# Vision tower with involution tokeniser, retention and top-k routed feed-forward layer

A Trainium2 kernel in raw Bass, and a series of changes to it. Each change is traced through the code, then its result is given.

The kernel takes eight images as four pairs and walks each pair through an involution tokeniser, a chunked retention layer and a top-k routed feed-forward layer, overlapping the next pair's early stages with the current pair's late ones. The tensor engine runs convolutions, transposes and products into the PSUM tensors `pa`, `pv`, `pt` and `ps`; the scalar engine evacuates many of their results and applies ReLU, GELU and squares; the vector and Pool engines do masks, norms, rotations, residuals and the router's digit search. Each engine has one hand-written instruction stream. Buffers such as `y_raw`, `patch`, `hid`, `V` and `QKT` are rings of two to four slots. Order between engines comes only from semaphores: `at(j, per_pair, n)` turns a pair and a step into a running count, one above the steps done, and producers increment after an instruction completes.

## The inputs

The reference program's inputs, by name, type and shape:

~~~text
x: float32 [8, 64, 64, 64]
cls_tok: float32 [1, 1, 64]
L0_tok_conv1_w: float32 [16, 64]
L0_tok_conv1_b: float32 [16]
L0_tok_bn_gamma: float32 [16]
L0_tok_bn_beta: float32 [16]
L0_tok_bn_mean: float32 [16]
L0_tok_bn_var: float32 [16]
L0_tok_conv2_w: float32 [9, 16]
L0_tok_conv2_b: float32 [9]
L0_attn_W_Q: float32 [64, 64]
L0_attn_W_K: float32 [64, 64]
L0_attn_W_V: float32 [64, 64]
L0_ffn_attention_mask: float32 [8, 1, 1, 1024]
L0_ffn_wr: float32 [64, 1]
L0_ffn_br: float32 [1]
L0_ffn_w1: float32 [64, 256]
L0_ffn_b1: float32 [256]
L0_ffn_w2: float32 [256, 64]
L0_ffn_b2: float32 [64]
~~~

## The kernel

This version passes the check below. Parts that the changes do not touch are left out, as marked.

~~~python
from contextlib import ExitStack
import concourse.bass as bass
import numpy as np
from concourse import mybir
B, C, H, W = 8, 64, 64, 64
NPAIR = B // 2
CR = C // 4
TAPS = 9
SEQ = C * H + 1
D = W
CH = C * H // 128
HID = 4 * D
GAMMA = 0.96875
SCALE_BASE = 512.0
EPS = 1e-5
TOPK = max(1, int(0.5 * SEQ)) - 1
HS, WS = 5, 16
WB = W // WS
NG = -(-H // HS)
PR, PC = HS + 2, WS + 2
YROW = CR + 1
ROWS_PER_CONV = 512 // W
NCONV = H // ROWS_PER_CONV
NSLOT = CH // 2
NFILL = CH // 4
NQ = CH // 2
NB = HID // 64
LQ, CQ = 4, CH // 4
LR, CP = 8, CH // 8
COLS = CH + 1
VRING, QRING, PRING = 4, 3, 8
CONST = {}
# ... lines 33 to 41 left out
NCONST = _layout()
def small_constants():
# ... lines 44 to 75 left out
    put("rep", TAPS, np.tile(np.eye(TAPS), 3))
# ... lines 77 to 88 left out
    put("digits", 128, np.tile(np.arange(1.0, 4.0), (128, 2)))
# ... lines 90 to 105 left out
def vit_tower(nc, x, cls_tok, conv1_w, conv1_b, bn_gamma, bn_beta, bn_mean, bn_var, conv2_w, conv2_b,
# ... lines 107 to 109 left out
    ALU, ACT, AX = mybir.AluOpType, mybir.ActivationFunctionType, mybir.AxisListType
    with ExitStack() as ctx:
        def sb(name, shape, dt=fp32):
            return ctx.enter_context(nc.sbuf_tensor(name, shape, dt))
        def sem(name):
            return ctx.enter_context(nc.semaphore(name))
        h_dram = nc.dram_tensor("h_scratch", [B, C * H * W], fp32, kind="Internal").ap()
# ... lines 117 to 140 left out
        gen_w = sb("gen_w", [128, 2, 3, PR * PC])
        ones_b = sb("ones_b", [128, 128], bf16)
        tri_b = sb("tri_b", [128, 128], bf16)
        half = sb("half", [128, 2 * CQ])
        xblk = sb("xblk", [128, WB, H + 2, PC])
        scores = sb("scores", [128, 2, 512])
        y_raw = scores
        y3 = sb("y3", [128, H, W])
        patch = sb("patch", [128, 2, WB, 128])
        taps = sb("taps", [128, 2, 2, HS, W])
        strip = sb("strip", [128, 4, HS, W])
        X = sb("X", [128, 2, CH, D])
        xn = sb("xn", [128, CH, 2, D])
        base = sb("base", [128, 2, CH, D])
        yraw = sb("yraw", [128, 2, CH, D])
        xT = sb("xT", [128, CH, 128])
        sq = sb("sq", [128, CH, D])
# ... lines 158 to 161 left out
        def piece(a, r):
            return a[:, :, CP * r:CP * r + CP, :]
# ... lines 164 to 175 left out
        V = sb("V", [128, VRING, 2, 128])
        QKT = sb("QKT", [128, QRING, 2, 2, 128])
        RT = scores[:, :, :].rearrange("p r (u c n) -> p r u c n", u=2, c=2)
        P = sb("P", [128, PRING, 2, D])
# ... lines 180 to 203 left out
        pa = ctx.enter_context(nc.psum_tensor("pa", [128, 2, 512], fp32))
        pv = ctx.enter_context(nc.psum_tensor("pv", [128, 512], fp32))
        pt = ctx.enter_context(nc.psum_tensor("pt", [128, 512], fp32))
        ps = ctx.enter_context(nc.psum_tensor("ps", [128, 4, 512], fp32))
# ... lines 208 to 236 left out
        def at(j, per_pair, n):
            reg, add = j
            return reg * per_pair + (1 + max(n + add * per_pair, 0)) if not isinstance(reg, int) \
                else 1 + max((reg + add) * per_pair + n, 0)
        def is_last(j):
            return isinstance(j[0], int) and j[0] == NPAIR - 1
# ... lines 243 to 245 left out
        def pair(j):
            return j[0] + j[1]
        def rows(g):
            return min(HS, H - HS * g)
        N_SETUP_LOADS = 16 * 17
        N_CONV_LOADS = 16 * 9
        NDIG = 8
        NREQ = 2 * NDIG + 2
        SUM_STRIPS = (1, 2, 4, 6)
        FIRST_ASKING = NG - 6
        TWICE, LATE = 9, 4
        LATE_FILLS = {1: 4, 2: 5, 5: 6, 6: 7}
        NEARLY = 6
        NCHAIN = 103
        NORMS = 2 * LQ
        NSTORED = 16 * (2 * LQ + 2)
# ... lines 262 to 329 left out
            def first():
                store_strips((0, 0))
                load_tokens((0, 0))
            def ffn(j, more):
                if more:
                    load_tokens((j[0], j[1] + 1))
                store_result(j)
            def retention(j):
                if not isinstance(j[0], int):
                    load_image((j[0], j[1] + 1))
# ... lines 340 to 342 left out
        def _(pool):
            def centre(j, kind, q):
                m = LQ * kind + q
                pool.wait_ge(s_mean, at(j, NORMS, m + 1))
                pool.wait_ge(s_xt, at(j, 2 * NFILL, NFILL * (kind - 1) + NFILL // LQ * (q + 1)))
                if kind == 0:
                    pool.wait_ge(s_w, at(j, LQ, 0))
                nc.gpsimd.tensor_tensor(quarter(xn, q), quarter(X, q), each_feature(stat(q, 1)),
                                        ALU.subtract).then_inc(s_cent, 1)
            def root(j, kind, q):
                pool.wait_ge(s_var, at(j, NORMS, LQ * kind + q + 1))
                nc.gpsimd.tensor_tensor(st[:, q, 4, :], st[:, q, 3, :], half[:, 0:2 * CQ], ALU.pow).then_inc(s_rstd, 1)
            def normalise(j, kind, q):
                pool.wait_ge(s_rstd, at(j, NORMS, LQ * kind + q + 1))
                nc.gpsimd.tensor_tensor(quarter(xn, q), quarter(xn, q), each_feature(stat(q, 4)),
                                        ALU.mult).then_inc(s_norm, 1)
# ... lines 359 to 364 left out
            def base_quarter(j, q):
                pool.wait_ge(s_norm, at(j, NORMS, LQ + q + 1))
                pool.wait_ge(s_fin, at(j, LR, 0))
                nc.gpsimd.tensor_tensor(quarter(base, q), quarter(X, q), quarter(xn, q), ALU.add).then_inc(s_base, 1)
            def add_terms(j, t):
                pool.wait_ge(s_rot, at(j, NSLOT, t + 1))
# ... lines 371 to 373 left out
                nc.gpsimd.tensor_tensor(o[:, :, 0, :], a[:, :, 0, :], b[:, :, 0, :], ALU.subtract)
                nc.gpsimd.tensor_tensor(o[:, :, 1, :], a[:, :, 1, :], b[:, :, 1, :], ALU.add).then_inc(s_qk, 1)
            def bias(j, r):
                pool.wait_ge(s_yev, at(j, NQ, NQ // LR * (r + 1)))
                nc.gpsimd.tensor_tensor(piece(yraw, r), piece(yraw, r),
                                        b2t[:, :].unsqueeze(1).unsqueeze(1).broadcast_to([128, 2, CP, D]),
                                        ALU.add).then_inc(s_yb, 1)
            for s in counting:
                pool.sem_inc(s, 1)
            pool.sem_inc(s_x, 16)
            for border in (xblk[:, :, 0, :], xblk[:, :, H + 1, :],
                           xblk[:, 0, 1:H + 1, 0:1], xblk[:, WB - 1, 1:H + 1, PC - 1:PC]):
                nc.gpsimd.memset(border, 0.0).then_inc(s_pad, 1)
            nc.gpsimd.memset(w1_bd[:, :, :, :], 0.0).then_inc(s_memz, 1)
            nc.gpsimd.memset(w2_bd[:, :, :, :], 0.0).then_inc(s_memz, 1)
            nc.gpsimd.memset(half[:, :], -0.5).then_inc(s_memz, 1)
            nc.gpsimd.memset(c2rep[:, :], 0.0).then_inc(s_memz, 1)
            pool.wait_ge(s_memz, 4)
            pool.wait_ge(s_setup, 5)
            nc.gpsimd.tensor_tensor(bns[:, 1:2], bns[:, 0:1], half[:, 0:1], ALU.pow).then_inc(s_setup, 1)
            def first():
                for n in (16, 30):
                    pool.wait_ge(s_setup, n)
                    nc.gpsimd.tensor_tensor(cst1[:, 3:4], cst1[:, 2:3], half[0:1, 0:1], ALU.pow).then_inc(s_setup, 1)
                centre((0, 0), 0, 0)
                centre((0, 0), 0, 1)
                for q in range(LQ):
                    root((0, 0), 0, q)
                add_terms((0, 0), 0)
# ... lines 403 to 421 left out
            def involution(j):
                jn = (j[0], j[1] - 1)
                router_product(jn, 0)
                root(jn, 1, 2)
                router_product(jn, 1)
                normalise(jn, 1, 2)
                router_product(jn, 2)
                for q in range(LQ - 1):
                    base_quarter(jn, q)
                root(jn, 1, 3)
                normalise(jn, 1, 3)
                router_product(jn, 3)
                base_quarter(jn, 3)
            def ffn(j, more):
                nx = (j[0], j[1] + 1)
                if more:
                    for q in (0, 1, 2):
                        centre(nx, 0, q)
                    root(nx, 0, 0)
                    normalise(nx, 0, 0)
                    for q in (1, 2, 3):
                        root(nx, 0, q)
                        normalise(nx, 0, q)
                for r in range(LR):
                    if more and r == LR - 1:
                        add_terms(nx, 0)
                    bias(j, r)
            walk(pool, first, retention, involution, ffn)
        @block.scalar
        def _(act):
            def cut_image(j, n, b):
                if b == 0:
                    act.wait_ge(s_app, at(j, NG, 0))
                    if n == 0 and isinstance(j[0], int):
                        act.wait_ge(s_x_first, 16)
                    else:
                        act.wait_ge(s_x, at(j, 32, 16 * (n + 1)))
                r0 = 1 + H // 2 * n
                first_col, last_col = max(WS * b - 1, 0), min(WS * b + WS + 1, W)
                d0 = first_col - (WS * b - 1)
                src = yraw[:, 0, :, :] if n == 1 and isinstance(j[0], int) else sq
                last = nc.scalar.activation(xblk[:, b, r0:r0 + H // 2, d0:d0 + last_col - first_col],
                                            src[:, :, first_col:last_col], ACT.Copy)
                if b == WB - 1:
                    last.then_inc(s_blk, 1)
            def relus(j, ns=range(NCONV)):
                for n in ns:
                    act.wait_ge(s_conv, at(j, NCONV, n + 1))
                    act.wait_ge(s_y3, at(j, NCONV, n - 1))
                    if n < 2 and not isinstance(j[0], int):
                        act.wait_ge(s_o, at((j[0], j[1] - 1), NSLOT, NSLOT - 1 + n))
                    nc.scalar.activation(y_raw[:, n % 2, :], pa[:, n % 2, :], ACT.Relu,
                                         bias=bns[:, 3:4], scale=bns[:, 2:3]).then_inc(s_yraw, 1)
            def involution(j, norm2=True):
                if norm2:
                    relus(j)
                for g in range(NG + 1):
                    if norm2 and g == 2:
                        square((j[0], j[1] - 1), 1, 3)
                    if g < NG:
                        K = (rows(g) + 2) * PC
                        act.wait_ge(s_pt, at(j, NG, g + 1))
                        act.wait_ge(s_app, at(j, NG, g - 1))
                        nc.scalar.activation(patch[0:K, g % 2, :, :].rearrange("p b c -> p (b c)"),
                                             p_patch[g % 2][0:K, :], ACT.Copy).then_inc(s_patch, 1)
                        if norm2 and g >= NG - NFILL:
                            read_fill((j[0], j[1] - 1), 1, g - NG + NFILL, pa[:, 1, :])
                    if g >= 1:
                        q = g - 1
                        nh = rows(q)
                        act.wait_ge(s_app, at(j, NG, q + 1))
                        act.wait_ge(s_strip[q % 4], at(j, 16 * len(range(q % 4, NG, 4)), 16 * (q // 4)))
                        nc.scalar.activation(strip[:, q % 4, 0:nh, :].rearrange("p h w -> p (h w)"),
                                             ps[:, 2 + q % 2, 0:nh * W], ACT.Copy).then_inc(s_strd, 1)
            def square(j, kind, q):
                m = LQ * kind + q
                act.wait_ge(s_cent, at(j, NORMS, m + 1))
                if kind:
                    act.wait_ge(s_out, at(j, NSTORED, 0))
                else:
                    act.wait_ge(s_blk, at(j, 2, 2))
                    act.wait_ge(s_ss, at(j, NORMS, m - 1))
                nc.scalar.activation(squares(kind, q), quarter(xn, q), ACT.Square).then_inc(s_sq, 1)
            def read_v(j, t):
                act.wait_ge(s_qkv, at(j, NSLOT, t + 1))
                act.wait_ge(s_o, at(j, NSLOT, t - VRING + 1))
                nc.scalar.activation(V[:, t % VRING, :, :].rearrange("p c d -> p (c d)"),
                                     pv[:, 0:256], ACT.Copy).then_inc(s_v, 1)
            def read_fill(j, kind, n, bank):
                act.wait_ge(s_xt, at(j, 2 * NFILL, NFILL * kind + n + 1))
                if kind:
                    act.wait_ge(s_qkv, at(j, NSLOT, NSLOT))
                else:
                    act.wait_ge(s_hid, at((j[0], j[1] - 1), NB * NQ, NB * (2 * n + 2)))
                nc.scalar.activation(xT[:, 4 * n:4 * n + 4, :].rearrange("p c l -> p (c l)"),
                                     bank, ACT.Copy).then_inc(s_xte, 1)
            def retention(j):
                for k in range(NSLOT + 1):
                    for n, first_slot in enumerate((5, 11)):
                        if not isinstance(j[0], int) and 0 <= k - first_slot < WB:
                            cut_image((j[0], j[1] + 1), n, k - first_slot)
                    if 1 <= k < NSLOT:
                        read_v(j, k)
                    if k >= 1:
                        t = k - 1
                        act.wait_ge(s_tr, at(j, NSLOT, t + 1))
                        act.wait_ge(s_o, at(j, NSLOT, t - QRING + 1))
                        nc.scalar.activation(QKT[:, t % QRING, :, :, :].rearrange("p c a l -> p (c a l)"),
                                             pt[:, :], ACT.Copy).then_inc(s_qkt, 1)
                    if k >= 8 and k % 4 == 0:
                        square(j, 1, k // 4 - 2)
                if is_last(j):
                    square(j, 1, 3)
            def ffn(j, more):
                if not more:
                    for n in range(NFILL // 2):
                        read_fill(j, 1, n, pa[:, n % 2, :])
                for k in range(NQ + 1):
                    if more and 4 <= k < 4 + LQ:
                        square((j[0], j[1] + 1), 0, k - 4)
                    if k < NQ:
                        for m in range(NB):
                            act.wait_ge(s_hid, at(j, NB * NQ, NB * k + (m | 1) + 1))
                            act.wait_ge(s_y, at(j, NQ, k - 1))
                            nc.scalar.activation(hid[:, k % 2, m, :],
                                                 ps[:, 2 * (k % 2) + m // 2, 256 * (m % 2):256 * (m % 2) + 256],
                                                 ACT.Gelu_apprx_tanh, bias=b1t[:, m:m + 1]).then_inc(s_gelu, 1)
                    if more and k >= NQ - NFILL and k < NQ:
                        read_fill((j[0], j[1] + 1), 0, k - NQ + NFILL, pv[:, :])
                    if not more and k in LATE_FILLS:
                        read_fill(j, 1, LATE_FILLS[k], pv[:, :])
                    if k >= 1:
                        q = k - 1
                        act.wait_ge(s_y, at(j, NQ, q + 1))
                        act.wait_ge(s_out, at(j, NSTORED, 0))
                        act.wait_ge(s_w, at(j, LQ, LQ))
                        nc.scalar.activation(yraw[:, :, 2 * q:2 * q + 2, :],
                                             pa[:, q % 2, 0:256].rearrange("p (c u d) -> p u c d", c=2, u=2),
                                             ACT.Copy).then_inc(s_yev, 1)
                    if more and k == NQ - 1:
                        read_v((j[0], j[1] + 1), 0)
                act.wait_ge(s_cls, at(j, 1, 1))
                for u in range(2):
                    act.dma_start(out[bass.ds(pair(j) * 2 + u, 1), 0, :], czz[:, D * u:D * u + D]).then_inc(s_out, 16)
            act.dma_start(cst[:, :], consts).then_inc(s_cload, 16)
            act.dma_start(bn5[:, 4:5], bn_var.rearrange("(p a) -> p a", a=1)).then_inc(s_cload, 16)
            act.dma_start(c1w[:, :], conv1_w).then_inc(s_cload, 16)
            act.dma_start(c2t[:, 0:CR], conv2_w).then_inc(s_cload, 16)
            act.dma_start(c2t[:, CR:YROW], conv2_b.rearrange("(p a) -> p a", a=1)).then_inc(s_cload, 16)
            act.wait_ge(s_pad, 4)
            for b in range(WB):
                cut_image((0, 0), 0, b)
            def first():
                for b in range(WB):
                    cut_image((0, 0), 1, b)
                act.wait_ge(s_setup, 11)
                relus((0, 0))
                involution((0, 0), norm2=False)
                act.wait_ge(s_setup, 35)
                for m in range(NB):
                    last = nc.scalar.activation(ccol[:, 2 + m:3 + m], pa[:, 0, 4 + m:5 + m],
                                                ACT.Gelu_apprx_tanh, bias=b1t[:, m:m + 1])
                last.then_inc(s_setup, 1)
                for q in range(LQ):
                    square((0, 0), 0, q)
                for n in range(NFILL):
                    read_fill((0, 0), 0, n, ps[:, n % 4, :])
                    if n == NFILL - 3:
                        read_v((0, 0), 0)
            walk(act, first, retention, involution, ffn)
        @block.vector
        def _(dve):
            def ln_sum(j, kind, q):
                m = LQ * kind + q
                if kind == 0:
                    dve.wait_ge(s_xl[q], at(j, 32, 32))
                else:
                    dve.wait_ge(s_h2, at(j, NSLOT, NSLOT // LQ * (q + 1)))
                dve.wait_ge(s_norm, at(j, NORMS, m + 1 - LQ))
                nc.vector.tensor_reduce(stat(q, 0), quarter(X, q), AX.X, ALU.add).then_inc(s_sum, 1)
                dve.wait_ge(s_sum, at(j, NORMS, m + 1))
                nc.vector.tensor_scalar(st[:, q, 1, :], st[:, q, 0, :], 1.0 / D, None, ALU.mult).then_inc(s_mean, 1)
            def ln_var(j, kind, q):
                m = LQ * kind + q
# ... lines 606 to 608 left out
                nc.vector.tensor_scalar(st[:, q, 3, :], st[:, q, 2, :], 1.0 / D, EPS, ALU.mult, ALU.add).then_inc(s_var, 1)
            def centre(j, kind, q):
                m = LQ * kind + q
                dve.wait_ge(s_mean, at(j, NORMS, m + 1))
                dve.wait_ge(s_cent, at(j, NORMS, m))
                dve.wait_ge(s_xt, at(j, 2 * NFILL, NFILL * (kind - 1) + NFILL // LQ * (q + 1)))
                if kind == 0:
                    dve.wait_ge(s_base, at(j, LQ, 0))
                nc.vector.tensor_tensor(quarter(xn, q), quarter(X, q), each_feature(stat(q, 1)),
                                        ALU.subtract).then_inc(s_cent, 1)
            def normalise(j, kind, q):
                m = LQ * kind + q
                dve.wait_ge(s_rstd, at(j, NORMS, m + 1))
                dve.wait_ge(s_norm, at(j, NORMS, m))
                nc.vector.tensor_tensor(quarter(xn, q), quarter(xn, q), each_feature(stat(q, 4)),
                                        ALU.mult).then_inc(s_norm, 1)
            def y3_mask(j, n):
                dve.wait_ge(s_yraw, at(j, NCONV, n + 1))
                r0 = n * ROWS_PER_CONV
                nc.vector.tensor_tensor(
                    y3[:, r0:r0 + ROWS_PER_CONV, :],
                    y_raw[:, n % 2, :].rearrange("p (h w) -> p h w", w=W),
                    const("ymask").unsqueeze(1).broadcast_to([128, ROWS_PER_CONV, W]),
                    ALU.mult).then_inc(s_y3, 1)
            def mask_taps(j, g, u):
                nh = rows(g)
                K = (nh + 2) * PC
                dve.wait_ge(s_gen, at(j, 2 * NG, 2 * g + u + 1))
                dve.wait_ge(s_app, at(j, NG, g - 1))
                shape = [K, nh, WB, WS]
                nc.vector.tensor_tensor(
                    taps[0:K, g % 2, u, 0:nh, :].rearrange("p h (b w) -> p h b w", w=WS),
                    ps[0:K, u, 0:nh * W].rearrange("p (h b w) -> p h b w", b=WB, w=WS),
                    const("tmask", K).rearrange("p (h w) -> p h w", w=WS)[:, 0:nh, :].unsqueeze(2).broadcast_to(shape),
                    ALU.mult).then_inc(s_taps, 1)
            def involution(j):
                for n in range(NCONV):
                    y3_mask(j, n)
                for g in range(NG):
                    for u in range(2):
                        mask_taps(j, g, u)
# ... lines 650 to 656 left out
            dve.wait_ge(s_zero, 1)
            dve.wait_ge(s_cload, N_CONV_LOADS)
            dve.wait_ge(s_memz, 4)
            nc.vector.tensor_copy(c2rep[:, :].rearrange("p (u n) -> p u n", u=2)[:, :, 0:3 * YROW]
# ... lines 661 to 685 left out
            def block_diagonals():
# ... lines 687 to 692 left out
                last.then_inc(s_zero, 1)
            def cls_norm(n, src, dst):
                after(n)
                nc.vector.tensor_reduce(cst1[:, 0:1], src, AX.X, ALU.add).then_inc(s_setup, 1)
                after(n + 1)
                nc.vector.tensor_scalar(cst1[:, 1:2], cst1[:, 0:1], 1.0 / D, None, ALU.mult).then_inc(s_setup, 1)
                after(n + 2)
                nc.vector.tensor_scalar(dst, src, cst1[:, 1:2], None, ALU.subtract).then_inc(s_setup, 1)
                after(n + 3)
                nc.vector.scalar_tensor_tensor(ctmp, dst, 1.0, dst, ALU.mult, ALU.mult,
# ... lines 703 to 777 left out
            def states(j, t):
                dve.wait_ge(s_u, at(j, NSLOT, t + 1))
                dve.wait_ge(s_o, at(j, NSLOT, t - 3))
                for c in range(2):
                    ch = 2 * t + c
# ... lines 783 to 789 left out
            def mask_scores(j, t):
                dve.wait_ge(s_sc, at(j, NSLOT, t + 1))
                dve.wait_ge(s_o, at(j, NSLOT, t - 1))
                nc.vector.tensor_tensor(RT[:, t % 2, :, :, :],
                                        ps[:, 0:2, 0:256].rearrange("p u (c n) -> p u c n", c=2),
                                        const("cmask").unsqueeze(1).unsqueeze(1).broadcast_to([128, 2, 2, 128]),
                                        ALU.mult).then_inc(s_ret, 1)
            def add_residual(j, t):
                dve.wait_ge(s_o, at(j, NSLOT, t + 1))
                xs = X[:, :, 2 * t:2 * t + 2, :]
                nc.vector.tensor_tensor(xs, ps[:, 2, 0:256].rearrange("p (c u d) -> p u c d", u=2, c=2), xs,
                                        ALU.add).then_inc(s_h2, 1)
            def retention(j):
                for k in range(NSLOT + 3):
                    if 2 <= k < NSLOT:
                        rotate(j, k)
                    if 0 <= k - 1 < NSLOT:
                        states(j, k - 1)
                    if 0 <= k - 2 < NSLOT:
                        mask_scores(j, k - 2)
                    if 0 <= k - 3 < NSLOT:
                        add_residual(j, k - 3)
                    if k >= 6 and k % 4 == 2 and (k < NSLOT or is_last(j)):
                        ln_sum(j, 1, k // 4 - 1)
                    if k >= 9 and k % 4 == 1:
                        ln_var(j, 1, k // 4 - 2)
                if is_last(j):
                    centre(j, 1, 3)
                    ln_var(j, 1, 3)
# ... lines 819 to 859 left out
            def take_digit(j, n):
                dve.wait_ge(s_cnt, at(j, NREQ, n + 1))
                link(j, nc.vector.tensor_scalar(dlt[:, :, :], counts(j, n), float(TOPK), None, ALU.is_ge))
                link(j, nc.vector.tensor_reduce(digit[:, :], dlt[:, :, :], AX.X, ALU.add))
                link(j, nc.vector.scalar_tensor_tensor(cand[:, :], digit[:, :], float(4 ** (NDIG - 1 - n % NDIG)),
                                                       cand[:, :], ALU.mult, ALU.add))
            def router_step(j, n):
# ... lines 867 to 880 left out
                else:
                    dve.wait_ge(s_cnt, at(j, NREQ, n))
                    above = counts(j, n - 1)[:, :, 0:1].rearrange("p u k -> p (u k)")
                    link(j, nc.vector.tensor_scalar(need[:, :], above, -1.0, float(TOPK), ALU.mult, ALU.add))
                    nc.vector.tensor_tensor(tie[:, :, :], lo[:, :, :], bc(), ALU.is_equal).then_inc(s_cmp, 1)
            def router_select(j):
                dve.wait_ge(s_cnt, at(j, NREQ, NREQ))
                inside, totals = pt[:, 64:64 + 2 * COLS], pt[:, 192:192 + 2 * COLS]
                for u in range(2):
# ... lines 890 to 901 left out
                link(j, nc.vector.tensor_tensor(cz, cy.unsqueeze(1).broadcast_to([1, 2, D]),
                                                wsel[0:1, :, 0:1].broadcast_to([1, 2, D]), ALU.mult))
                nc.vector.tensor_tensor(cz, cz, cbase.unsqueeze(1).broadcast_to([1, 2, D]), ALU.add).then_inc(s_cls, 1)
                assert chained[0] == NCHAIN, chained[0]
            def involution_and_router(j):
                jn = (j[0], j[1] - 1)
                for n in range(NCONV):
                    y3_mask(j, n)
                    if n == 1:
                        ln_sum(jn, 1, 3)
                for g in range(NG):
                    for u in range(2):
                        mask_taps(j, g, u)
                    if g == 0:
                        centre(jn, 1, 3)
# ... lines 917 to 922 left out
                    if g >= FIRST_ASKING:
                        router_step(jn, g - FIRST_ASKING)
                router_step(jn, NEARLY)
            def ffn(j, more):
                nx = (j[0], j[1] + 1)
                sums = {NEARLY + 3 + q: q for q in range(LQ)}
                variances = {NEARLY + 5 + q: q for q in range(LQ)}
                if not more:
                    router_keys(j)
                for n in range(NEARLY + 1 if more else 0, NREQ):
                    router_step(j, n)
                    if more and n in sums:
                        ln_sum(nx, 0, sums[n])
                    if more and sums.get(n) == 3:
                        centre(nx, 0, 3)
                    if more and n in variances:
                        ln_var(nx, 0, variances[n])
                router_select(j)
                if more:
                    first_state(nx)
                for r in range(LR):
                    if more and r >= LR - 2:
                        rotate(nx, r - (LR - 2))
                    dve.wait_ge(s_yb, at(j, LR, r + 1))
                    nc.vector.tensor_tensor(piece(yraw, r), piece(yraw, r),
                                            wsel[:, :, 1 + CP * r:1 + CP * r + CP].unsqueeze(3).broadcast_to([128, 2, CP, D]),
                                            ALU.mult).then_inc(s_mul, 1)
                    dve.wait_ge(s_mul, at(j, LR, r + 1))
                    dve.wait_ge(s_base, at(j, LQ, r * LQ // LR + 1))
                    nc.vector.tensor_tensor(piece(yraw, r), piece(yraw, r), piece(base, r),
                                            ALU.add).then_inc(s_fin, 1)
            walk(dve, first, retention, involution_and_router, ffn)
        @block.tensor
        def _(pe):
            mm = nc.tensor.matmul
            def conv(j, n):
                pe.wait_ge(s_yraw, at(j, NCONV, n - 1))
                pe.wait_ge(s_rot, at(j, NSLOT, min(n, 1) - 1))
                pe.wait_ge(s_blk, at(j, 2, 1 + 2 * n // NCONV))
                r0 = 1 + n * ROWS_PER_CONV
                mm(pa[:, n % 2, :].rearrange("p (h b w) -> p b h w", b=WB, w=WS), w1_conv[:, :],
                   xblk[:, :, r0:r0 + ROWS_PER_CONV, 1:WS + 1], start=True, stop=True).then_inc(s_conv, 1)
            def count(j, n):
                pe.wait_ge(s_cmp, at(j, NREQ, n + 1))
                if n < NREQ - 1:
                    mm(counts(j, n), ones_b[:, :], part[:, :, :], start=True, stop=True).then_inc(s_cnt, 1)
                else:
                    ties = tie[:, :, :].rearrange("p u c -> p (u c)")
                    mm(pt[:, 64:64 + 2 * COLS], tri_b[:, :], ties, start=True, stop=True)
                    mm(pt[:, 192:192 + 2 * COLS], ones_b[:, :], ties, start=True, stop=True).then_inc(s_cnt, 1)
            def fill(j, kind, n, bank, ahead=0):
                pe.wait_ge(s_norm, at(j, NORMS, LQ * kind + n // (NFILL // LQ) + 1))
                pe.wait_ge(s_xte, at(j, 2 * NFILL, NFILL * kind + n - min(n, ahead)))
                for c in range(4):
                    last = nc.tensor.transpose(bank[:, 128 * c:128 * c + 128],
                                               xn[:, 4 * n + c, :, :].rearrange("p u d -> p (u d)"), const("ident"))
                last.then_inc(s_xt, 1)
            def involution(j):
                looped = not isinstance(j[0], int)
                jn = (j[0], j[1] - 1)
                for n in range(2 if looped else 0, NCONV):
                    conv(j, n)
                pe.wait_ge(s_gen_w, 1)
                pe.wait_ge(s_yraw, at(j, NCONV, NCONV))
                pe.wait_ge(s_h2, at(j, NSLOT, 0))
                pe.wait_ge(s_qkt, at(j, NSLOT, 0))
                pe.wait_ge(s_v, at(j, NSLOT, 0))
                pe.wait_ge(s_state, at(j, CH + 1, 0))
                for k in range(NG + 1):
                    if k < NG:
                        g, nh = k, rows(k)
                        K = (nh + 2) * PC
                        pe.wait_ge(s_patch, at(j, NG, g - 1))
                        for b in range(WB):
                            last = nc.tensor.transpose(p_patch[g % 2][0:K, 128 * b:128 * b + 128],
                                                       xblk[:, b, HS * g:HS * g + nh + 2, :].rearrange("p r s -> p (r s)"),
                                                       const("ident"))
                        last.then_inc(s_pt, 1)
                        pe.wait_ge(s_y3, at(j, NCONV, (HS * g + nh - 1) // ROWS_PER_CONV + 1))
                        for u in range(2):
                            pe.wait_ge(s_taps, at(j, 2 * NG, 2 * (g - 1) + u + 1))
                            dst = ps[0:K, u, 0:nh * W].rearrange("p (h w) -> p h w", w=W)
                            for rh in range(3):
                                last = mm(dst[:, rh:nh:3, :], gen_w[:, u, rh, 0:K],
                                          y3[:, HS * g + rh:HS * g + nh:3, :], start=True, stop=True)
                            last.then_inc(s_gen, 1)
                        if looped and k > FIRST_ASKING:
                            count(jn, k - 1 - FIRST_ASKING)
                        if looped and k >= NG - NFILL:
                            fill(jn, 1, k - NG + NFILL, pa[:, 1, :])
                    if k >= 1:
                        g, nh = k - 1, rows(k - 1)
                        K = (nh + 2) * PC
                        pe.wait_ge(s_patch, at(j, NG, g + 1))
                        pe.wait_ge(s_taps, at(j, 2 * NG, 2 * g + 2))
                        pe.wait_ge(s_strd, at(j, NG, g - 1))
                        for b in range(WB):
                            for u in range(2):
                                dst = ps[64 * u:64 * u + 64, 2 + g % 2, 0:nh * W].rearrange("p (h w) -> p h w", w=W)
                                last = mm(dst[:, :, WS * b:WS * b + WS], patch[0:K, g % 2, b, 64 * u:64 * u + 64],
                                          taps[0:K, g % 2, u, 0:nh, WS * b:WS * b + WS], start=True, stop=True)
                        last.then_inc(s_app, 1)
            def project(j, t, fills=NFILL):
                pe.wait_ge(s_yev, at((j[0], j[1] - 1), NQ, NQ - 1 + min(t, 1)))
                pe.wait_ge(s_xte, at(j, 2 * NFILL, fills))
                pe.wait_ge(s_rot, at(j, NSLOT, t - 1))
                pe.wait_ge(s_v, at(j, NSLOT, t))
                for c in range(2):
                    lhsT = xT[:, 2 * t + c, :]
                    mm(pa[:, t % 2, 256 * c:256 * c + 256], lhsT,
                       wqk_bd[:, :, :, :, :].rearrange("p a u e j -> p (a u e j)"), start=True, stop=True)
                    last = mm(pv[:, 128 * c:128 * c + 128], lhsT,
                              wv_bd[:, :, :].rearrange("p u d -> p (u d)"), start=True, stop=True)
                last.then_inc(s_qkv, 1)
            def retention(j):
# ... lines 1038 to 1041 left out
                pe.wait_ge(s_patch, at(j, NG, NG))
                pe.wait_ge(s_yraw, at(j, NCONV, NCONV))
                pe.wait_ge(s_xte, at(j, 2 * NFILL, NFILL))
                for k in range(NSLOT + 3):
                    if 2 <= k < NSLOT:
                        project(j, k)
                    if not is_last(j) and NSLOT <= k < NSLOT + 2:
                        conv((j[0], j[1] + 1), k - NSLOT)
                    if 0 <= k - 1 < NSLOT:
                        t = k - 1
                        pe.wait_ge(s_qk, at(j, NSLOT, t + 1))
                        pe.wait_ge(s_qkt, at(j, NSLOT, t))
                        src = qk[:, t % 2, :].rearrange("p (c a n) -> p c a n", c=2, a=2)
                        for c in range(2):
# ... lines 1056 to 1071 left out
                        for c in range(2):
                            for u in range(2):
                                r = slice(64 * u, 64 * u + 64)
                                last = mm(ps[:, u, 128 * c:128 * c + 128], QKT[r, t % QRING, c, 1, :],
                                          QKT[r, t % QRING, c, 0, :], start=True, stop=True)
                        last.then_inc(s_sc, 1)
                    if 0 <= k - 3 < NSLOT:
                        t = k - 3
                        pe.wait_ge(s_ret, at(j, NSLOT, t + 1))
                        pe.wait_ge(s_state, at(j, CH + 1, 2 * t + 2))
                        pe.wait_ge(s_h2, at(j, NSLOT, t))
                        for c in range(2):
                            mm(ps[:, 2, 128 * c:128 * c + 128], QKT[:, t % QRING, c, 0, :],
                               P[:, (2 * t + c - 1) % PRING, :, :].rearrange("p u d -> p (u d)"),
                               start=True, stop=False)
                            for u in range(2):
                                last = mm(ps[:, 2, 128 * c + 64 * u:128 * c + 64 * u + 64], RT[:, t % 2, u, c, :],
                                          V[:, t % VRING, c, 64 * u:64 * u + 64], start=False, stop=(u == 1))
                        last.then_inc(s_o, 1)
            def ffn(j, more):
                pe.wait_ge(s_h2, at(j, NSLOT, NSLOT))
                pe.wait_ge(s_state, at(j, CH + 1, CH + 1))
                pe.wait_ge(s_qkt, at(j, NSLOT, NSLOT))
                if more:
                    nx = (j[0], j[1] + 1)
                    pe.wait_ge(s_taps, at(nx, 2 * NG, 2 * NG))
                    pe.wait_ge(s_yraw, at(nx, NCONV, NCONV))
                    pe.wait_ge(s_patch, at(nx, NG, NG))
                if not more:
                    for n in range(NFILL // 2):
                        fill(j, 1, n, pa[:, n % 2, :], ahead=1)
                asked = NEARLY - 1 if more else 0
                for k in range(NQ + 1):
                    if k < NQ:
                        pe.wait_ge(s_xte, at(j, 2 * NFILL, NFILL + k // 2 + 1))
                        if more and k == 1:
                            pe.wait_ge(s_strd, at(nx, NG, NG))
                        for m in range(NB):
                            pe.wait_ge(s_gelu, at(j, NB * NQ, NB * (k - 2) + (m | 1) + 1))
                            mm(ps[:, 2 * (k % 2) + m // 2, 256 * (m % 2):256 * (m % 2) + 256],
                               w1_bd[:, m, :, :].rearrange("p u h -> p (u h)"),
                               xT[:, 2 * k:2 * k + 2, :].rearrange("p c l -> p (c l)"),
                               start=True, stop=True).then_inc(s_hid, 1)
                            if m == 1 and (more or k >= LATE) and asked < NREQ:
                                count(j, asked)
                                asked += 1
                    if more and k >= NQ - NFILL and k < NQ:
                        fill(nx, 0, k - NQ + NFILL, pv[:, :])
                    if not more and k in LATE_FILLS:
                        fill(j, 1, LATE_FILLS[k], pv[:, :])
                    if more and k == NQ:
                        project(nx, 0)
                    if k == 1 and more:
                        pe.wait_ge(s_cmp, at(j, NREQ, NEARLY + 1))
                    if k == 1 and not more:
                        pe.wait_ge(s_xte, at(j, 2 * NFILL, NFILL + NFILL // 2))
                    if k >= 1:
                        q = k - 1
                        pe.wait_ge(s_gelu, at(j, NB * NQ, NB * q + NB))
                        pe.wait_ge(s_yev, at(j, NQ, q - 1))
                        for c in range(2):
                            if c and k >= (TWICE if more else LATE) and asked < NREQ:
                                count(j, asked)
                                asked += 1
                            for m in range(NB):
                                last = mm(pa[:, q % 2, 128 * c:128 * c + 128], hid[:, q % 2, m, 128 * c:128 * c + 128],
                                          w2_bd[:, m, :, :].rearrange("p u d -> p (u d)"),
                                          start=(m == 0), stop=(m == NB - 1))
                        last.then_inc(s_y, 1)
                if more:
                    project(nx, 1)
                for n in range(asked, NREQ):
                    count(j, n)
            pe.wait_ge(s_cload, N_CONV_LOADS)
            pe.wait_ge(s_setup, 1)
            mm(pa[0:27, 0, 0:128], const("rep", TAPS), c2rep[:, :], start=True, stop=True).then_inc(s_setup, 1)
# ... lines 1148 to 1158 left out
            def class_token():
                pe.wait_ge(s_yraw, at((0, 0), NCONV, NCONV))
                pe.wait_ge(s_load, N_SETUP_LOADS)
                pe.wait_ge(s_setup, 18)
# ... lines 1163 to 1185 left out
            def first():
                involution((0, 0))
                class_token()
                pe.wait_ge(s_strd, at((0, 0), NG, NG))
                for n in range(NFILL):
                    if n >= NFILL - 2:
                        project((0, 0), n - (NFILL - 2), fills=1)
                    fill((0, 0), 0, n, ps[:, n % 4, :], ahead=3)
            walk(pe, first, retention, involution, ffn)
_INS = ['x', 'cls_tok', 'L0_tok_conv1_w', 'L0_tok_conv1_b', 'L0_tok_bn_gamma', 'L0_tok_bn_beta', 'L0_tok_bn_mean',
        'L0_tok_bn_var', 'L0_tok_conv2_w', 'L0_tok_conv2_b', 'L0_attn_W_Q', 'L0_attn_W_K', 'L0_attn_W_V',
        'L0_ffn_wr', 'L0_ffn_br', 'L0_ffn_w1', 'L0_ffn_b1', 'L0_ffn_w2', 'L0_ffn_b2']
def kernel(**inputs):
# ... lines 1199 to 1206 left out
    for name, a in feeds:
        arrays[f"in_{name}_dram"] = a
        args.append(nc.dram_tensor(f"in_{name}_dram", a.shape, _mybir.dt.from_np(a.dtype), kind="ExternalInput").ap())
    args.append(nc.dram_tensor("out_0_dram", (B, SEQ, D), _mybir.dt.float32, kind="ExternalOutput").ap())
# ... lines 1211 to 1214 left out
~~~

## The check

Each version is built for the chip and then run in the instruction-level simulator with its race detector on. The run must end, and the outputs must be finite and agree with the reference within bounds. A version can fail by a data race (a PSUM bank conflict among them), a semaphore race, a deadlock, NaN or inf, wrong values, a read of memory that it has not written, or a refusal by the build. The simulator fills memory that was never written with NaN and refuses most reads of bytes that still belong to an earlier tile.

## Change 1, to the kernel above

~~~diff
--- before.py
+++ after.py
@@ -144,10 +144,10 @@
         half = sb("half", [128, 2 * CQ])
         xblk = sb("xblk", [128, WB, H + 2, PC])
         scores = sb("scores", [128, 2, 512])
-        y_raw = scores
         y3 = sb("y3", [128, H, W])
         patch = sb("patch", [128, 2, WB, 128])
         taps = sb("taps", [128, 2, 2, HS, W])
+        y_raw = taps[:, :, :, :, :].rearrange("p r u h w -> p (r u h w)")[:, 0:1024].rearrange("p (r n) -> p r n", r=2)
         strip = sb("strip", [128, 4, HS, W])
         X = sb("X", [128, 2, CH, D])
         xn = sb("xn", [128, CH, 2, D])
@@ -468,8 +468,8 @@
                 for n in ns:
                     act.wait_ge(s_conv, at(j, NCONV, n + 1))
                     act.wait_ge(s_y3, at(j, NCONV, n - 1))
-                    if n < 2 and not isinstance(j[0], int):
-                        act.wait_ge(s_o, at((j[0], j[1] - 1), NSLOT, NSLOT - 1 + n))
+                    if n == 0:
+                        act.wait_ge(s_app, at(j, NG, 0))
                     nc.scalar.activation(y_raw[:, n % 2, :], pa[:, n % 2, :], ACT.Relu,
                                          bias=bns[:, 3:4], scale=bns[:, 2:3]).then_inc(s_yraw, 1)
             def involution(j, norm2=True):
@@ -809,6 +809,8 @@
                         mask_scores(j, k - 2)
                     if 0 <= k - 3 < NSLOT:
                         add_residual(j, k - 3)
+                    if not is_last(j) and k >= NSLOT:
+                        y3_mask((j[0], j[1] + 1), k - NSLOT)
                     if k >= 6 and k % 4 == 2 and (k < NSLOT or is_last(j)):
                         ln_sum(j, 1, k // 4 - 1)
                     if k >= 9 and k % 4 == 1:
@@ -905,9 +907,9 @@
                 assert chained[0] == NCHAIN, chained[0]
             def involution_and_router(j):
                 jn = (j[0], j[1] - 1)
-                for n in range(NCONV):
+                for n in range(3, NCONV):
                     y3_mask(j, n)
-                    if n == 1:
+                    if n == 5:
                         ln_sum(jn, 1, 3)
                 for g in range(NG):
                     for u in range(2):
@@ -980,7 +982,7 @@
             def involution(j):
                 looped = not isinstance(j[0], int)
                 jn = (j[0], j[1] - 1)
-                for n in range(2 if looped else 0, NCONV):
+                for n in range(5 if looped else 0, NCONV):
                     conv(j, n)
                 pe.wait_ge(s_gen_w, 1)
                 pe.wait_ge(s_yraw, at(j, NCONV, NCONV))
@@ -1045,8 +1047,8 @@
                 for k in range(NSLOT + 3):
                     if 2 <= k < NSLOT:
                         project(j, k)
-                    if not is_last(j) and NSLOT <= k < NSLOT + 2:
-                        conv((j[0], j[1] + 1), k - NSLOT)
+                    if not is_last(j) and k >= NSLOT:
+                        conv((j[0], j[1] + 1), 2 * (k - NSLOT))
                     if 0 <= k - 1 < NSLOT:
                         t = k - 1
                         pe.wait_ge(s_qk, at(j, NSLOT, t + 1))
@@ -1075,6 +1077,8 @@
                                 last = mm(ps[:, u, 128 * c:128 * c + 128], QKT[r, t % QRING, c, 1, :],
                                           QKT[r, t % QRING, c, 0, :], start=True, stop=True)
                         last.then_inc(s_sc, 1)
+                    if not is_last(j) and NSLOT <= k < NSLOT + 2:
+                        conv((j[0], j[1] + 1), 2 * (k - NSLOT) + 1)
                     if 0 <= k - 3 < NSLOT:
                         t = k - 3
                         pe.wait_ge(s_ret, at(j, NSLOT, t + 1))
~~~

The change moves y_raw from scores into the first 1024 elements per partition of taps, and runs five of the next pair's convolutions and three of its y3_mask calls during retention. Two things are to be checked: whether the mask_taps writes at g = 0 are ordered after the last y3_mask reads of y_raw, and whether the conv, relus and y3_mask waits in retention form no cycle.

`taps` holds 2 * 2 * 5 * 64 = 1280 elements per partition. `y_raw[:, 0, :]` is elements 0 to 511, and `mask_taps(j, 0, 0)` writes elements 0 to 319 of 126 partitions. Its `s_app` wait is at -1, which for pair (0, 0) `at` clamps to the start value, so only `s_gen` orders it. The first `s_gen` stands behind `pe.wait_ge(s_yraw, at(j, NCONV, NCONV))`, hence behind relu 7, which waited at n - 1 = 6 masks. The strip's own `s_y3` wait asks for 4 // 8 + 1 = 1 mask. Masks 0 to 5 are ordered; `y3_mask(j, 6)`, which reads `y_raw[:, 0, :]`, is not.

On the chip the queue is strict FIFO and `y3_mask(j, 7)` runs between the two, so what is broken is the check's rule that a wait must order them.

In retention, conv 2 at k = 17 needs relu 0, behind the scalar engine's last QKT copy, fed at k = 16. Conv 4 at k = 18 needs relu 2, which needs conv 2 and mask 0 from the vector engine's k = 16. Each wait points backwards, so no cycle forms. The overwrite of `taps` is a data race.

Verdict: it fails with a data race.

Result: the version failed with a data race.

~~~text
RaceCondition: Single-core race (core 0)
WRITE(taps) without proper synchronization with prior op READ(taps) which is DVE instruction #29, but this WRITE is only synchronized with DVE instructions through #28.
Prior Instruction I-2202 : DVE TensorTensor wait:S[relu_done]>=8 out=[dt.float32@y3_set+3072:[[4096, 128], [1, 512]]] in=[dt.float32@taps_set:[[1280, 128], [1, 512]], dt.float32@cst_set+512:[[1390, 128], [0, 8], [1, 64]]] op=AluOpType.mult  update:S[y3_ready]++1
Current Instruction I-2207 : DVE TensorTensor wait:S[involution_done]>=1 out=[dt.float32@taps_set:[[1280, 126], [1, 320]]] in=[dt.float32@ps_set:[[2048, 126], [1, 320]], dt.float32@cst_set+576:[[1390, 126], [16, 5], [0, 4], [1, 16]]] op=AluOpType.mult  update:S[taps_masked]++1
~~~

## Change 2, to the kernel above

~~~diff
--- before.py
+++ after.py
@@ -537,8 +537,8 @@
                     for n in range(NFILL // 2):
                         read_fill(j, 1, n, pa[:, n % 2, :])
                 for k in range(NQ + 1):
-                    if more and 4 <= k < 4 + LQ:
-                        square((j[0], j[1] + 1), 0, k - 4)
+                    if more and 5 <= k < 5 + LQ:
+                        square((j[0], j[1] + 1), 0, k - 5)
                     if k < NQ:
                         for m in range(NB):
                             act.wait_ge(s_hid, at(j, NB * NQ, NB * k + (m | 1) + 1))
@@ -568,7 +568,7 @@
             act.dma_start(c1w[:, :], conv1_w).then_inc(s_cload, 16)
             act.dma_start(c2t[:, 0:CR], conv2_w).then_inc(s_cload, 16)
             act.dma_start(c2t[:, CR:YROW], conv2_b.rearrange("(p a) -> p a", a=1)).then_inc(s_cload, 16)
-            act.wait_ge(s_pad, 4)
+            act.wait_ge(s_pad, 1)
             for b in range(WB):
                 cut_image((0, 0), 0, b)
             def first():
@@ -926,7 +926,7 @@
             def ffn(j, more):
                 nx = (j[0], j[1] + 1)
                 sums = {NEARLY + 3 + q: q for q in range(LQ)}
-                variances = {NEARLY + 5 + q: q for q in range(LQ)}
+                variances = {NEARLY + 6 + q: q for q in range(LQ)}
                 if not more:
                     router_keys(j)
                 for n in range(NEARLY + 1 if more else 0, NREQ):
@@ -1112,7 +1112,8 @@
                                w1_bd[:, m, :, :].rearrange("p u h -> p (u h)"),
                                xT[:, 2 * k:2 * k + 2, :].rearrange("p c l -> p (c l)"),
                                start=True, stop=True).then_inc(s_hid, 1)
-                            if m == 1 and (more or k >= LATE) and asked < NREQ:
+                            if (m == 1 and (more or k >= LATE) or m == 3 and k >= (TWICE if more else LATE)) \
+                                    and asked < NREQ:
                                 count(j, asked)
                                 asked += 1
                     if more and k >= NQ - NFILL and k < NQ:
@@ -1130,9 +1131,6 @@
                         pe.wait_ge(s_gelu, at(j, NB * NQ, NB * q + NB))
                         pe.wait_ge(s_yev, at(j, NQ, q - 1))
                         for c in range(2):
-                            if c and k >= (TWICE if more else LATE) and asked < NREQ:
-                                count(j, asked)
-                                asked += 1
                             for m in range(NB):
                                 last = mm(pa[:, q % 2, 128 * c:128 * c + 128], hid[:, q % 2, m, 128 * c:128 * c + 128],
                                           w2_bd[:, m, :, :].rearrange("p u d -> p (u d)"),
~~~

The change lowers the scalar engine's s_pad wait to 1, runs square and ln_var one step later in ffn, and moves the second count of a step to m == 3. Two things are to be checked: whether all xblk border memsets finish before the tensor engine transposes the borders, and whether the waits of count, router_step, ln_var and square form no cycle.

The four `xblk` memsets are the first of eight on the Pool engine; the eighth clears `c2rep`. `cut_image` writes rows 1 to 64, in block 0 columns 1 to 17 and in block 3 columns 0 to 16, so it touches no border; `conv` reads columns 1 to 16 of those rows. Of the printed code only the involution transposes read borders. The tensor engine's setup product reads `c2rep`, which the vector engine fills after `dve.wait_ge(s_memz, 4)`. By the Trainium skill's "GPSIMD Engine Reference" each core starts an instruction after finishing its share of the one before, and completion needs all eight cores' writes landed. The eighth memset therefore covers the first four.

With `more`, counts 5 to 13 stand at k = 0 to 8, then 14, 15 at k = 9 and 16, 17 at k = 10. A count at k needs gelus through k - 2. Count 13 + q follows `ln_var` q, which needs square q at scalar step 5 + q: 5 to 8 against k = 8, 9, 9, 10. Squares 2 and 3, at steps 7 and 8, need counts 11 and 12 at k = 6 and 7, hence gelus 4 and 5. Every wait points backwards.

Verdict: it passes the check.

Result: the version passed the check.

## Change 3, on top of change 2

~~~diff
--- before.py
+++ after.py
@@ -381,9 +381,9 @@
             for s in counting:
                 pool.sem_inc(s, 1)
             pool.sem_inc(s_x, 16)
-            for border in (xblk[:, :, 0, :], xblk[:, :, H + 1, :],
-                           xblk[:, 0, 1:H + 1, 0:1], xblk[:, WB - 1, 1:H + 1, PC - 1:PC]):
-                nc.gpsimd.memset(border, 0.0).then_inc(s_pad, 1)
+            for border in (xblk[:, :, 0, :], xblk[:, :, H + 1, :], xblk[:, 0, :, 0:1], xblk[:, WB - 1, :, PC - 1:PC]):
+                last = nc.gpsimd.memset(border, 0.0)
+            last.then_inc(s_pad, 1)
             nc.gpsimd.memset(w1_bd[:, :, :, :], 0.0).then_inc(s_memz, 1)
             nc.gpsimd.memset(w2_bd[:, :, :, :], 0.0).then_inc(s_memz, 1)
             nc.gpsimd.memset(half[:, :], -0.5).then_inc(s_memz, 1)
~~~

The change extends the two xblk column memsets over all H + 2 rows and leaves one s_pad increment, on the last of the four memsets. Two things are to be checked: whether that one increment orders all four memsets before the tensor engine's reads of the xblk borders, and whether the corner elements, written by two memsets each, are written without a race.

After the loop `last` is the memset of `xblk[:, WB - 1, :, PC - 1:PC]`, and its single increment meets `act.wait_ge(s_pad, 1)` of the version it starts from. By the Trainium skill's "GPSIMD Engine Reference" a core starts an instruction when it has finished its share of the one before, and an instruction completes when all eight cores' writes have landed. The fourth memset's completion covers the other three. The scalar engine then cuts the image and raises `s_blk`, which `conv` awaits ahead of the transposes, so this place holds.

`xblk` is [128, 4, 66, 18]. The first memset writes row 0 of all blocks, the second row 65. The third now runs rows 0 to 65 of block 0, column 0, so it writes row 0 and row 65 of that column again; the fourth repeats this in block 3, column 17. The former range `1:H + 1` kept all four disjoint.

No `pool.wait_ge` stands between the memsets, and the first three raise no semaphore. The third writes the corner of the first unordered, a data race to the check. A chip would take no harm: one core serves that partition in both, and both store 0.0.

Verdict: it fails with a data race.

Result: the version failed with a data race.

~~~text
RaceCondition: Single-core race (core 0)
WRITE(xblk) without proper synchronization with prior op WRITE(xblk) which is Pool instruction #5, but this WRITE is only synchronized with Pool instructions through #4.
Prior Instruction I-438 :  PL Memset out=[dt.float32@xblk_set:[[4752, 128], [1188, 4], [1, 18]]] mode=Const constant=0 
Current Instruction I-440 :  PL Memset out=[dt.float32@xblk_set:[[4752, 128], [18, 66]]] mode=Const constant=0 
~~~

## Change 4, to the kernel above

~~~diff
--- before.py
+++ after.py
@@ -144,10 +144,10 @@
         half = sb("half", [128, 2 * CQ])
         xblk = sb("xblk", [128, WB, H + 2, PC])
         scores = sb("scores", [128, 2, 512])
-        y_raw = scores
         y3 = sb("y3", [128, H, W])
         patch = sb("patch", [128, 2, WB, 128])
         taps = sb("taps", [128, 2, 2, HS, W])
+        y_raw = taps[:, :, :, :, :].rearrange("p r u h w -> p (r u h w)")[:, 0:1024].rearrange("p (r n) -> p r n", r=2)
         strip = sb("strip", [128, 4, HS, W])
         X = sb("X", [128, 2, CH, D])
         xn = sb("xn", [128, CH, 2, D])
@@ -468,15 +468,14 @@
                 for n in ns:
                     act.wait_ge(s_conv, at(j, NCONV, n + 1))
                     act.wait_ge(s_y3, at(j, NCONV, n - 1))
-                    if n < 2 and not isinstance(j[0], int):
-                        act.wait_ge(s_o, at((j[0], j[1] - 1), NSLOT, NSLOT - 1 + n))
+                    if n == 0:
+                        act.wait_ge(s_app, at(j, NG, 0))
                     nc.scalar.activation(y_raw[:, n % 2, :], pa[:, n % 2, :], ACT.Relu,
                                          bias=bns[:, 3:4], scale=bns[:, 2:3]).then_inc(s_yraw, 1)
             def involution(j, norm2=True):
-                if norm2:
-                    relus(j)
+                relus(j)
                 for g in range(NG + 1):
-                    if norm2 and g == 2:
+                    if norm2 and g == 3:
                         square((j[0], j[1] - 1), 1, 3)
                     if g < NG:
                         K = (rows(g) + 2) * PC
@@ -513,8 +512,9 @@
                     act.wait_ge(s_qkv, at(j, NSLOT, NSLOT))
                 else:
                     act.wait_ge(s_hid, at((j[0], j[1] - 1), NB * NQ, NB * (2 * n + 2)))
+                src = pa[:, n % 2, :] if bank is None else bank
                 nc.scalar.activation(xT[:, 4 * n:4 * n + 4, :].rearrange("p c l -> p (c l)"),
-                                     bank, ACT.Copy).then_inc(s_xte, 1)
+                                     src, ACT.Copy).then_inc(s_xte, 1)
             def retention(j):
                 for k in range(NSLOT + 1):
                     for n, first_slot in enumerate((5, 11)):
@@ -535,10 +535,10 @@
             def ffn(j, more):
                 if not more:
                     for n in range(NFILL // 2):
-                        read_fill(j, 1, n, pa[:, n % 2, :])
+                        read_fill(j, 1, n, None)
                 for k in range(NQ + 1):
-                    if more and 4 <= k < 4 + LQ:
-                        square((j[0], j[1] + 1), 0, k - 4)
+                    if more and 5 <= k < 5 + LQ:
+                        square((j[0], j[1] + 1), 0, k - 5)
                     if k < NQ:
                         for m in range(NB):
                             act.wait_ge(s_hid, at(j, NB * NQ, NB * k + (m | 1) + 1))
@@ -564,7 +564,8 @@
                 for u in range(2):
                     act.dma_start(out[bass.ds(pair(j) * 2 + u, 1), 0, :], czz[:, D * u:D * u + D]).then_inc(s_out, 16)
             act.dma_start(cst[:, :], consts).then_inc(s_cload, 16)
-            act.dma_start(bn5[:, 4:5], bn_var.rearrange("(p a) -> p a", a=1)).then_inc(s_cload, 16)
+            for n, a in enumerate((conv1_b, bn_mean, bn_gamma, bn_beta, bn_var)):
+                act.dma_start(bn5[:, n:n + 1], a.rearrange("(p a) -> p a", a=1)).then_inc(s_cload, 16)
             act.dma_start(c1w[:, :], conv1_w).then_inc(s_cload, 16)
             act.dma_start(c2t[:, 0:CR], conv2_w).then_inc(s_cload, 16)
             act.dma_start(c2t[:, CR:YROW], conv2_b.rearrange("(p a) -> p a", a=1)).then_inc(s_cload, 16)
@@ -634,6 +635,8 @@
                 nh = rows(g)
                 K = (nh + 2) * PC
                 dve.wait_ge(s_gen, at(j, 2 * NG, 2 * g + u + 1))
+                if g == 0:
+                    dve.wait_ge(s_y3, at(j, NCONV, NCONV))
                 dve.wait_ge(s_app, at(j, NG, g - 1))
                 shape = [K, nh, WB, WS]
                 nc.vector.tensor_tensor(
@@ -809,6 +812,8 @@
                         mask_scores(j, k - 2)
                     if 0 <= k - 3 < NSLOT:
                         add_residual(j, k - 3)
+                    if not is_last(j) and k >= NSLOT:
+                        y3_mask((j[0], j[1] + 1), k - NSLOT)
                     if k >= 6 and k % 4 == 2 and (k < NSLOT or is_last(j)):
                         ln_sum(j, 1, k // 4 - 1)
                     if k >= 9 and k % 4 == 1:
@@ -905,9 +910,9 @@
                 assert chained[0] == NCHAIN, chained[0]
             def involution_and_router(j):
                 jn = (j[0], j[1] - 1)
-                for n in range(NCONV):
+                for n in range(3, NCONV):
                     y3_mask(j, n)
-                    if n == 1:
+                    if n == 5:
                         ln_sum(jn, 1, 3)
                 for g in range(NG):
                     for u in range(2):
@@ -980,7 +985,7 @@
             def involution(j):
                 looped = not isinstance(j[0], int)
                 jn = (j[0], j[1] - 1)
-                for n in range(2 if looped else 0, NCONV):
+                for n in range(5 if looped else 0, NCONV):
                     conv(j, n)
                 pe.wait_ge(s_gen_w, 1)
                 pe.wait_ge(s_yraw, at(j, NCONV, NCONV))
@@ -1045,8 +1050,8 @@
                 for k in range(NSLOT + 3):
                     if 2 <= k < NSLOT:
                         project(j, k)
-                    if not is_last(j) and NSLOT <= k < NSLOT + 2:
-                        conv((j[0], j[1] + 1), k - NSLOT)
+                    if not is_last(j) and k >= NSLOT:
+                        conv((j[0], j[1] + 1), 2 * (k - NSLOT))
                     if 0 <= k - 1 < NSLOT:
                         t = k - 1
                         pe.wait_ge(s_qk, at(j, NSLOT, t + 1))
@@ -1075,6 +1080,8 @@
                                 last = mm(ps[:, u, 128 * c:128 * c + 128], QKT[r, t % QRING, c, 1, :],
                                           QKT[r, t % QRING, c, 0, :], start=True, stop=True)
                         last.then_inc(s_sc, 1)
+                    if not is_last(j) and NSLOT <= k < NSLOT + 2:
+                        conv((j[0], j[1] + 1), 2 * (k - NSLOT) + 1)
                     if 0 <= k - 3 < NSLOT:
                         t = k - 3
                         pe.wait_ge(s_ret, at(j, NSLOT, t + 1))
~~~

The change places y_raw in taps, starts the next pair's convolutions and masks in retention, calls relus unconditionally in involution, delays square, and issues five bn5 loads from the scalar engine. Two things are to be checked: whether s_yraw rises by exactly NCONV for pair (0, 0), and whether the wait on s_cload for N_CONV_LOADS covers every load that increments it.

`first()` on the scalar engine calls `relus((0, 0))` and then `involution((0, 0), norm2=False)`, whose first line is now `relus(j)`. That is 8 + 8 = 16 increments of `s_yraw` against NCONV = 8, a fault. It lies behind `act.wait_ge(s_setup, 11)`, while the loads below stand at the head of the same stream and are met first.

`N_CONV_LOADS` is 16 * 9 = 144. In the kernel the scalar engine issues `cst`, `bn5[:, 4:5]`, `c1w` and two parts of `c2t`: 5 * 16 = 80. Since `dve.wait_ge(s_cload, N_CONV_LOADS)` is met there, four loads, 64, come from another engine's queue, and columns 0 to 3 of `bn5` are what remains to be filled. The diff leaves those four in place and issues columns 0 to 3 from the scalar engine as well: 13 loads, 208.

Each of these columns is now written by two DMA queues with no wait between. The Trainium skill's "DMA: Bandwidth & Descriptors" gives only the completion semaphore as order. The wait for 144 also passes with 64 increments, four loads' worth, outstanding. The double write of `bn5` is a data race.

Verdict: it fails with a data race.

Result: the version failed with a data race.

~~~text
RaceCondition: Single-core race (core 0)
WRITE(bn5) without proper synchronization with prior op WRITE(bn5) that updates conv_weights_loaded to 32, but this WRITE only waited on conv_weights_loaded >= 0. Both are SDMA packets (numbered per (queue, engine) ring, over the whole run, in the order their producers registered them): prior is packets on HWDGE queue of Activation (qActDynamicHW) engines 0,1,2,3,4,5,6,7,8,9,10,11,12,13,14,15 (#1 on engine 0); current is packets on HWDGE queue of SP (qSPDynamicHW) engines 0,1,2,3,4,5,6,7,8,9,10,11,12,13,14,15 (#1 on engine 0): different DMA queues, and nothing but a waited semaphore orders pac [cut]
[cut]
~~~
